# A change to a kernel

A Trainium2 kernel in Tile for eight cores. Each change is traced through the code before it is run; then its result is given, and at the end why.

## The inputs

From the reference program:

~~~python
kernel_name = 'mk_prb_d1_jaxref_r4_402321'
~~~

The reference program's inputs, by name, type and shape, before any split over the cores:

~~~text
L0_attn_x: bfloat16 [2, 4096, 256]
L0_attn_W_el: bfloat16 [256, 24]
L0_attn_b_el: bfloat16 [24]
L0_attn_W_le: bfloat16 [24, 256]
L0_attn_b_le: bfloat16 [256]
L0_ffn_w1: bfloat16 [256, 1024]
L0_ffn_b1: bfloat16 [1024]
L0_ffn_w2: bfloat16 [1024, 256]
L0_ffn_b2: bfloat16 [256]
~~~

## The kernel

This version passes the check below.

~~~python
import math
import ml_dtypes
import numpy as np
import concourse.bass as bass
import concourse.tile as tile
from concourse import mybir
from concourse.libnrt import (
    PhysicalAddress,
    get_dma_mask_from_physical,
    logical_to_physical_core_id,
)
N_CORES = 8
D_MODEL = 256
D_HID = 1024
N_TOK = 8192
TOK = N_TOK // N_CORES
P = 128
NT = TOK // P
NQ = 4
TQ = NT // NQ
NG = NT // 4
QTOK = TQ * P
NB = 24
HB = D_HID // P
CW = D_MODEL + NB
N_WARM = 10
PE = mybir.EngineType.PE
ACT = mybir.EngineType.Activation
DVE = mybir.EngineType.DVE
BF = mybir.dt.bfloat16
F32 = mybir.dt.float32
ALU = mybir.AluOpType
ACTF = mybir.ActivationFunctionType
AX = mybir.AxisListType
POOL = mybir.EngineType.Pool
SP = mybir.EngineType.SP
GOLAY_A = np.array(
    [
        [1, 1, 1, 0, 1, 1, 1, 0, 0, 0, 1, 1],
        [1, 1, 0, 1, 1, 1, 0, 0, 0, 1, 1, 0],
        [1, 0, 1, 1, 1, 0, 0, 0, 1, 1, 0, 1],
        [0, 1, 1, 1, 0, 0, 0, 1, 1, 0, 1, 1],
        [0, 0, 0, 0, 1, 1, 1, 1, 1, 1, 1, 1],
        [1, 1, 1, 1, 0, 0, 0, 0, 0, 0, 0, 0],
        [0, 0, 0, 0, 1, 1, 1, 1, 0, 0, 0, 0],
        [1, 1, 0, 0, 1, 1, 0, 0, 1, 1, 0, 0],
        [1, 0, 1, 0, 1, 0, 1, 0, 1, 0, 1, 0],
        [0, 1, 0, 1, 0, 1, 0, 1, 0, 1, 0, 1],
        [1, 0, 0, 1, 1, 0, 0, 1, 1, 0, 0, 1],
        [0, 1, 1, 0, 0, 1, 1, 0, 0, 1, 1, 0],
    ],
    dtype=np.float32,
)
def input_shard_spec():
    return {}
def _bf16_consts():
    n = np.arange(D_MODEL)
    ang = 2.0 * np.pi * np.outer(n, n) / D_MODEL
    hart = (np.cos(ang) + np.sin(ang)) / 16.0
    hart = hart.reshape(2, P, D_MODEL).transpose(1, 0, 2)
    return np.ascontiguousarray(hart).astype(ml_dtypes.bfloat16)
def _small_consts():
    hmat = np.concatenate([GOLAY_A.T, np.eye(12, dtype=np.float32)], axis=1)
    chk = np.zeros((P, 48), np.float32)
    for t in range(4):
        chk[32 * t : 32 * t + NB, 12 * t : 12 * t + 12] = hmat.T
    packed = np.ascontiguousarray(np.concatenate([np.eye(P), chk], axis=1).astype(ml_dtypes.bfloat16))
    packed = packed.view(np.float32)
    p = np.arange(P)
    e = p[:, None] * 8 + np.arange(8)[None, :]
    sc = np.array([2.0, 4.0, 8.0, 16.0, 32.0])
    inside = e[:, None, :] < (sc * sc)[None, :, None]
    limit = np.where(inside, 0.0, -3.0e38)
    lx = np.log(sc)
    den = 5.0 * np.sum(lx * lx) - np.sum(lx) ** 2
    coef = -(5.0 * lx - np.sum(lx)) / den
    val = e + 1.0
    table = coef[None, :, None] * np.log(val)[:, None, :]
    k = np.stack([p, p + P], axis=1)
    ka = np.abs(np.where(k < 128, k, k - 256)) / 256.0 + 1e-08
    base = np.concatenate([np.pi - ka, np.pi / 2 + ka], axis=1)
    slope = np.concatenate([-1.0 - 0.5 * ka, -1.0 - 0.1 * ka * ka], axis=1)
    quad = np.full((P, 4), -0.2)
    parts = [limit.reshape(P, 40), val, table.reshape(P, 40), base, slope, quad]
    return np.concatenate([packed] + [a.astype(np.float32) for a in parts], axis=1)
def kernel(tc: tile.TileContext, ins: dict, outs: list) -> None:
    nc = tc.nc
    out = outs[0]
    x = ins["L0_attn_x"][:, :, :].rearrange("b s d -> (b s) d")
    hart_d = nc.inline_tensor(_bf16_consts(), name="hart_c")
    cf_np = _small_consts()
    cf_d = nc.inline_tensor(cf_np, name="cf")
    CF = cf_np.shape[1]
    with (
        tc.sbuf_pool(name="sb", bufs=1) as sb,
        tc.psum_pool(name="ps_t", bufs=1) as ps_t,
        tc.psum_pool(name="ps_h", bufs=4) as ps_h,
        tc.psum_pool(name="ps_o", bufs=2) as ps_o,
        tc.psum_pool(name="ps_m", bufs=1) as ps_m,
    ):
        xs = sb.tile([P, 8], BF, name="xs")
        cf = sb.tile([P, CF], F32, name="cf_s")
        xt = [sb.tile([P, n, D_MODEL], BF, name=f"x{i}") for i, n in enumerate((1, 1, TQ, NT - 2 * TQ))]
        def xtile(t):
            return xt[t][:, 0, :] if t < 2 else xt[2][:, t - 2, :] if t < 4 else xt[3][:, t - 4, :]
        def xtiles(a, b):
            return xt[2][:, a - 2 : b - 2, :] if a < 4 else xt[3][:, a - 4 : b - 4, :]
        w1 = [sb.tile([P, 2, D_HID // 2], BF, name=f"w1{i}") for i in range(2)]
        w2 = sb.tile([P, HB, D_MODEL], BF, name="w2")
        hx = sb.tile([P, 2, D_MODEL], BF, name="hx")
        wel = sb.tile([P, 2, NB], BF, name="wel")
        b1r = sb.tile([HB, P], BF, name="b1r")
        belb = sb.tile([P, NB], BF, name="belb")
        w4b = sb.tile([P, D_MODEL], BF, name="w4b")
        w4 = sb.tile([P, D_MODEL], BF, name="w4")
        w1v = ins["L0_ffn_w1"][:, :].rearrange("(c p) h -> p c h", p=P)
        nc.scalar.dma_start(out=xs[:], in_=x[0:4, :].rearrange("r (p e) -> (r p) e", e=8))
        hh = D_HID // 2
        for arm in tc.SwitchCoreId([SP], n=256):
            rank = arm.logical % N_CORES
            xm = x[rank * TOK : (rank + 1) * TOK, :].rearrange("(p t) d -> p t d", t=NT)
            for t in range(TQ):
                nc.sync.dma_start(out=xt[t][:], in_=xm[:, t : t + 1, :])
            nc.sync.dma_start(out=cf[:], in_=cf_d[:, :])
            nc.sync.dma_start(out=xt[2][:], in_=xm[:, TQ : 2 * TQ, :])
            nc.sync.dma_start(out=w1[0][:], in_=w1v[:, :, 0:hh])
            nc.sync.dma_start(out=w1[1][:], in_=w1v[:, :, hh:])
            nc.sync.dma_start(out=xt[3][:], in_=xm[:, 2 * TQ :, :])
        nc.sync.dma_start(out=hx[:], in_=hart_d[:, :, :])
        nc.sync.dma_start(out=w2[:], in_=ins["L0_ffn_w2"][:, :].rearrange("(c p) d -> p c d", p=P))
        nc.sync.dma_start(
            out=belb[:], in_=ins["L0_attn_b_el"][:].rearrange("(o n) -> o n", o=1).broadcast_to([P, NB])
        )
        warm = sb.tile([P, 256], BF, name="warm")
        nc.vector.memset(warm[:], 0.0)
        rowavg = sb.tile([P, P], BF, name="rowavg")
        nc.vector.memset(rowavg[:], 0.0)
        blkavg = sb.tile([P, 4], BF, name="blkavg")
        nc.vector.memset(blkavg[:], 0.0)
        for r in range(4):
            nc.vector.memset(rowavg[32 * r : 32 * r + 32, 32 * r : 32 * r + 32], 1.0 / D_MODEL)
        for b, n in enumerate((1, 2, 8, 32)):
            nc.vector.memset(blkavg[0:n, b : b + 1], 0.25 ** (b + 1))
        ones_b = sb.tile([P, P], BF, name="ones_b")
        nc.vector.memset(ones_b[:], 1.0)
        ones = sb.tile([P, P], F32, name="ones")
        nc.vector.memset(ones[:], 1.0)
        neg_half = sb.tile([P, 4], F32, name="neg_half")
        nc.vector.memset(neg_half[:], -0.5)
        eps = sb.tile([P, 1], F32, name="eps")
        nc.vector.memset(eps[:], 1e-05)
        junk = sb.tile([P, 3], F32, name="junk")
        nc.vector.memset(w4[:], 0.0)
        nc.vector.memset(w4b[:], 0.0)
        bits = [sb.tile([P, 4, 32], BF, name=f"bits{g}") for g in range(NG)]
        for g in range(NG):
            nc.vector.memset(bits[g][:], 1.0)
        nc.gpsimd.dma_start(out=b1r[:], in_=ins["L0_ffn_b1"][:].rearrange("(c p) -> c p", p=P))
        nc.gpsimd.dma_start(out=wel[:], in_=ins["L0_attn_W_el"][:, :].rearrange("(c p) n -> p c n", p=P))
        nc.sync.dma_start(out=w4[0:NB, :], in_=ins["L0_attn_W_le"][:, :])
        for i, b in enumerate(("L0_attn_b_le", "L0_ffn_b2")):
            nc.sync.dma_start(
                out=w4[NB + i : NB + i + 1, :], in_=ins[b][:].rearrange("(o d) -> o d", o=1)
            )
        o = 0
        def cut(n):
            nonlocal o
            o += n
            return cf[:, o - n : o]
        packed = cut(P // 2 + 24).bitcast(BF)
        ident, chk = packed[:, 0:P], packed[:, P : P + 48]
        limit = cut(40).rearrange("p (b e) -> p b e", b=5)
        val = cut(8)
        table = cut(40)
        base, slope, quad = cut(4), cut(4), cut(4)
        pw = ps_o.tile([P, 512], F32, name="po")
        def warm_up(n):
            for _ in range(n):
                nc.tensor.matmul(pw[:, 0:256], lhsT=warm[:, 0:P], rhs=warm[:], start=True, stop=True)
        xnT = [sb.tile([P, 2, n * P], BF, name=f"xnT{q}") for q, n in enumerate((TQ, TQ, 2 * TQ))]
        mv = [sb.tile([P, 2], F32, name=f"mv{t}") for t in range(2)] + [None] * (NT - 2)
        rstd = [sb.tile([P, 1], F32, name=f"rstd{t}") for t in range(2)] + [None] * (NT - 2)
        mv4 = sb.tile([P, 4, 2], F32, name="mv4")
        rstd4 = sb.tile([P, 4], F32, name="rstd4")
        xn = [sb.tile([P, D_MODEL], BF, name=f"xn{t}") for t in range(NT)]
        mv2 = sb.tile([P, 2, 2], F32, name="mv2b")
        rstd2 = sb.tile([P, 2], F32, name="rstd2b")
        for t in range(2, NT):
            m, r, o = (mv2, rstd2, t - 2) if t < 4 else (mv4, rstd4, t - 4)
            mv[t], rstd[t] = m[:, o, :], r[:, o : o + 1]
        bst = [sb.tile([P, 6], F32, name=f"bst{t}") for t in range(NT)]
        def stats(t):
            nc.vector.bn_stats(out=bst[t][:], in_=xtile(t))
        def aggr(t):
            nc.vector.bn_aggr(out=mv[t][:], in_=bst[t][:])
        def root_act(t):
            nc.scalar.activation(
                out=rstd[t][:], in_=mv[t][:, 1:2], func=ACTF.Abs_reciprocal_sqrt, bias=eps[:], scale=1.0
            )
        def root_pool(r, v, n):
            nc.gpsimd.tensor_scalar(out=r, in0=v, scalar1=1e-05, scalar2=None, op0=ALU.add)
            nc.gpsimd.tensor_tensor(out=r, in0=r, in1=neg_half[:, 0:n], op=ALU.pow)
        def root_eps(t):
            nc.vector.tensor_scalar(out=rstd[t], in0=mv[t][:, 1:2], scalar1=1e-05, scalar2=None, op0=ALU.add)
            nc.gpsimd.tensor_tensor(out=rstd[t], in0=rstd[t], in1=neg_half[:, 0:1], op=ALU.pow)
        def norm(t):
            nc.vector.tensor_scalar(
                out=xn[t][:],
                in0=xtile(t),
                scalar1=mv[t][:, 0:1],
                scalar2=rstd[t][:],
                op0=ALU.subtract,
                op1=ALU.mult,
            )
        def new_pt():
            pt = ps_t.tile([P, 1024], BF, name="pt")
            return pt, pt[:, 0 : 2 * QTOK].rearrange("p (c t) -> p c t", c=2)
        def turn(t, ptv):
            tt = t % TQ
            for c in range(2):
                nc.tensor.transpose(ptv[:, c, tt * P : (tt + 1) * P], xn[t][:, c * P : (c + 1) * P], ident)
        pm = ps_m.tile([P, 512], F32, name="pm")
        mean = sb.tile([P, 5], F32, name="mean")
        xl = sb.tile([P, 5, 8], F32, name="xl")
        above = sb.tile([P, 5, 8], BF, name="above")
        hit = sb.tile([P, 5, 8], F32, name="hit")
        hsum = sb.tile([P, 1], F32, name="hsum")
        dd = sb.tile([P, 1], F32, name="dd")
        arg = sb.tile([P, 4], F32, name="arg")
        sn = sb.tile([P, 4], F32, name="sn")
        g = sb.tile([P, 2], F32, name="g")
        def dim_sums():
            pv = pm[:, 0:40].rearrange("p (b e) -> p b e", b=5)
            for b in range(5):
                lhsT = rowavg[:] if b == 4 else blkavg[:, b : b + 1].broadcast_to([P, P])
                n = 4 if b == 0 else 8
                nc.tensor.matmul(pv[:, b, 0:n], lhsT=lhsT, rhs=xs[:, 0:n], start=True, stop=True)
        def dim_means():
            pv = pm[:, 0:40].rearrange("p (b e) -> p b e", b=5)
            nc.vector.tensor_reduce(out=mean[:, 0:1], in_=pv[:, 0, 0:4], axis=AX.X, op=ALU.add)
            nc.vector.tensor_reduce(out=mean[:, 1:5], in_=pv[:, 1:5, :], axis=AX.X, op=ALU.add)
        def dim_mask():
            nc.gpsimd.tensor_tensor(out=xl[:], in0=xs[:].unsqueeze(1).broadcast_to([P, 5, 8]), in1=limit, op=ALU.add)
        def dim_above():
            nc.vector.tensor_tensor(
                out=above[:], in0=xl[:], in1=mean[:].unsqueeze(2).broadcast_to([P, 5, 8]), op=ALU.is_gt
            )
        def dim_count():
            for e in range(8):
                nc.tensor.matmul(pm[:, 40:45], lhsT=ones_b[:], rhs=above[:, :, e], start=e == 0, stop=e == 7)
        def dim_hit():
            nc.vector.tensor_tensor(
                out=hit[:],
                in0=val.unsqueeze(1).broadcast_to([P, 5, 8]),
                in1=pm[:, 40:45].unsqueeze(2).broadcast_to([P, 5, 8]),
                op=ALU.is_equal,
            )
        def dim_fit():
            hf = hit[:].rearrange("p b e -> p (b e)")
            nc.vector.scalar_tensor_tensor(
                out=hf, in0=hf, scalar=1.0, in1=table, op0=ALU.mult, op1=ALU.mult, accum_out=hsum[:]
            )
            nc.tensor.matmul(pm[:, 45:46], lhsT=ones[:], rhs=hsum[:], start=True, stop=True)
        def dim_clip():
            nc.vector.tensor_scalar(out=dd[:], in0=pm[:, 45:46], scalar1=1.0, scalar2=2.0, op0=ALU.max, op1=ALU.min)
        def horner(c0, c1):
            nc.vector.scalar_tensor_tensor(out=arg[:], in0=c0, scalar=dd[:], in1=c1, op0=ALU.mult, op1=ALU.add)
        hTs = [sb.tile([P, HB, n * P], BF, name=f"hT{q}") for q, n in enumerate((TQ, TQ, 2 * TQ))]
        def place(t):
            q = min(t // TQ, 2)
            return q, slice((t - q * TQ) * P, (t - q * TQ + 1) * P)
        def w1_of(hb, c):
            hh = HB // 2
            return w1[hb // hh][:, c, (hb % hh) * P : (hb % hh + 1) * P]
        def mm1_mul(ph, q, hh, ts):
            for i in range(2):
                for c in range(2):
                    nc.tensor.matmul(
                        ph[:, i, ts], lhsT=w1_of(2 * hh + i, c), rhs=xnT[q][:, c, ts], start=c == 0, stop=c == 1
                    )
        def mm1_act(ph, q, hh):
            for i in range(2):
                hb = 2 * hh + i
                nc.scalar.activation(
                    out=hTs[q][:, hb, :], in_=ph[:, i, :], func=ACTF.Gelu, bias=b1t[:, hb : hb + 1], scale=1.0
                )
        def mm1(q, hh):
            ph = ps_h.tile([P, 2, QTOK], F32, name="ph")
            mm1_mul(ph, q, hh, slice(0, QTOK))
            mm1_act(ph, q, hh)
        def mm1_some(ph, per, hbs, ts):
            n = ts.stop - ts.start
            phv = ph[:].rearrange("p a t -> p (a t)").rearrange("p (i t) -> p i t", t=n)
            for hb in hbs:
                for c in range(2):
                    nc.tensor.matmul(
                        phv[:, hb % per, :], lhsT=w1_of(hb, c), rhs=xnT[2][:, c, ts], start=c == 0, stop=c == 1
                    )
            for hb in hbs:
                nc.scalar.activation(
                    out=hTs[2][:, hb, ts], in_=phv[:, hb % per, :], func=ACTF.Gelu, bias=b1t[:, hb : hb + 1], scale=1.0
                )
        def mm1_pair(hh):
            ph = ps_h.tile([P, 2, QTOK], F32, name="ph")
            mm1_some(ph, 2, range(2 * hh, 2 * hh + 2), slice(0, QTOK))
        def mm1_half(t, hf, ph):
            mm1_some(ph, 4, range(4 * hf, 4 * hf + 4), slice((t - 4) * P, (t - 3) * P))
        b1t = sb.tile([P, HB], F32, name="b1t")
        nbel = sb.tile([P, NB], F32, name="nbel")
        hg = sb.tile([P, 2, D_MODEL], BF, name="hg")
        hwg = sb.tile([P, 2, NB], BF, name="hwg")
        cm = sb.tile([P, D_MODEL], BF, name="cm")
        lm = sb.tile([P, 2, NB], BF, name="lm")
        cT = [sb.tile([P, P], BF, name=f"cT{g}") for g in range(NG)]
        def golay(gi):
            b = bits[gi]
            bf = b[:].rearrange("p t n -> p (t n)")
            pl = ps_m.tile([P, 512], F32, name="pm")
            plv = pl[:, 0 : 4 * 32].rearrange("p (t n) -> p t n", n=32)
            for t in range(4):
                q, ts = place(4 * gi + t)
                for c in range(2):
                    nc.tensor.matmul(
                        plv[:, t, 0:NB],
                        lhsT=xnT[q][:, c, ts],
                        rhs=lm[:, c, :],
                        start=c == 0,
                        stop=c == 1,
                    )
            nc.vector.tensor_tensor(
                out=b[:, :, 0:NB],
                in0=plv[:, :, 0:NB],
                in1=nbel[:].unsqueeze(1).broadcast_to([P, 4, NB]),
                op=ALU.is_gt,
            )
            yield
            bT = sb.tile([P, P], BF, name=f"bT{gi}")
            pt = ps_m.tile([P, 512], F32, name="pm")[:, 0 : P // 2].bitcast(BF)
            nc.tensor.transpose(pt, bf, ident)
            nc.vector.tensor_copy(out=bT[:], in_=pt)
            yield
            pk = ps_m.tile([P, 512], F32, name="pm")
            nc.tensor.matmul(pk[:, 0:48], lhsT=bT[:], rhs=chk, start=True, stop=True)
            syn = sb.tile([P, 4, 12], BF, name=f"syn{gi}")
            nc.vector.tensor_scalar(
                out=syn[:].rearrange("p t n -> p (t n)"), in0=pk[:, 0:48], scalar1=0.5, scalar2=None, op0=ALU.is_gt
            )
            wt = sb.tile([P, 4], F32, name=f"wt{gi}")
            yield
            nc.vector.tensor_reduce(out=wt[:], in_=syn[:], axis=AX.X, op=ALU.add)
            yield
            nc.vector.scalar_tensor_tensor(
                out=syn[:],
                in0=wt[:].unsqueeze(2).broadcast_to([P, 4, 12]),
                scalar=3.5,
                in1=syn[:],
                op0=ALU.is_le,
                op1=ALU.mult,
            )
            yield
            nc.vector.tensor_tensor(out=b[:, :, 0:12], in0=b[:, :, 0:12], in1=syn[:], op=ALU.not_equal)
            yield
            pt = ps_m.tile([P, 512], F32, name="pm")[:, 0 : P // 2].bitcast(BF)
            nc.tensor.transpose(pt, bf, ident)
            nc.vector.tensor_copy(out=cT[gi][:], in_=pt)
            yield
        def mm2_hb(t, dst, hb, start, stop=False):
            q, ts = place(t)
            nc.tensor.matmul(dst, lhsT=hTs[q][:, hb, ts], rhs=w2[:, hb, :], start=start, stop=stop)
        COLS = (slice(0, D_MODEL // 2), slice(D_MODEL // 2, D_MODEL))
        def mm2_lin(t, dst):
            q, ts = place(t)
            nc.tensor.matmul(dst, lhsT=xnT[q][:, 0, ts], rhs=cm[:], start=False, stop=False)
            for d in range(2):
                nc.tensor.matmul(dst[:, COLS[d]], lhsT=xnT[q][:, 1, ts], rhs=cm[:, COLS[1 - d]], start=False, stop=False)
        def mm2_fix(t, dst, start, stop, d=slice(0, D_MODEL)):
            r = slice(32 * (t % 4), 32 * (t % 4) + 32)
            nc.tensor.matmul(dst, lhsT=cT[t // 4][r, :], rhs=w4[r, d], start=start, stop=stop)
        chunks = [(0, 2)] + [(t, t + 1) for t in range(2, NT)]
        osb = [sb.tile([P, b - a, D_MODEL], BF, name=f"o{a}") for a, b in chunks]
        otile = [osb[k][:, t - a, :] for k, (a, b) in enumerate(chunks) for t in range(a, b)]
        def new_po():
            return ps_o.tile([P, TQ, D_MODEL], F32, name="po")
        def add_x(t, po):
            nc.vector.tensor_tensor(out=otile[t], in0=po[:, t % TQ, :], in1=xtile(t), op=ALU.add)
        def mm2_rest(t, po):
            dst = po[:, t % TQ, :]
            mm2_lin(t, dst)
            for hb in range(HB):
                mm2_hb(t, dst, hb, False, hb == HB - 1)
        t0, t1 = slice(0, P), slice(P, 2 * P)
        with tc.manual_schedule(engines={PE, ACT, DVE, POOL}):
            nc.scalar.activation(out=junk[:, 0:1], in_=eps[:], func=ACTF.Abs_reciprocal_sqrt)
            warm_up(N_WARM)
            dim_sums()
            warm_up(6)
            stats(0)
            aggr(0)
            root_act(0)
            dim_means()
            stats(1)
            dim_mask()
            norm(0)
            aggr(1)
            root_act(1)
            dim_above()
            pt0, ptv0 = new_pt()
            turn(0, ptv0)
            nc.scalar.copy(out=xnT[0][:, :, t0], in_=ptv0[:, :, t0])
            nc.scalar.activation(out=junk[:, 1:2], in_=eps[:], func=ACTF.Sin)
            dim_count()
            warm_up(1)
            stats(2)
            norm(1)
            turn(1, ptv0)
            dim_hit()
            aggr(2)
            root_pool(rstd[2], mv[2][:, 1:2], 1)
            phs0 = [ps_h.tile([P, 2, QTOK], F32, name="ph") for hh in range(HB // 2)]
            mm1_mul(phs0[0], 0, 0, t0)
            dim_fit()
            ptb = pm[:, 256 : 256 + HB // 2].bitcast(BF)
            nc.tensor.transpose(ptb, b1r[:], ident[0:HB, 0:HB])
            mm1_mul(phs0[1], 0, 1, t0)
            stats(3)
            nc.vector.tensor_copy(out=xnT[0][:, :, t1], in_=ptv0[:, :, t1])
            dim_clip()
            aggr(3)
            horner(quad, slope)
            root_eps(3)
            horner(arg[:], base)
            nc.scalar.activation(out=sn[:], in_=arg[:], func=ACTF.Sin, scale=1.0)
            nc.scalar.activation(out=junk[:, 2:3], in_=eps[:], func=ACTF.Gelu)
            nc.gpsimd.tensor_tensor(out=g[:], in0=sn[:, 0:2], in1=sn[:, 2:4], op=ALU.mult)
            nc.vector.tensor_copy(out=b1t[:], in_=ptb)
            norm(2)
            norm(3)
            for hh in range(2):
                mm1_mul(phs0[hh], 0, hh, t1)
                mm1_act(phs0[hh], 0, hh)
            mm1_mul(phs0[2], 0, 2, slice(0, QTOK))
            mm1_act(phs0[2], 0, 2)
            pt1, ptv1 = new_pt()
            turn(2, ptv1)
            mm1_mul(phs0[3], 0, 3, slice(0, QTOK))
            mm1_act(phs0[3], 0, 3)
            hwp = pm[:, 64 : 64 + 2 * NB].rearrange("p (c n) -> p c n", c=2)
            for kb in range(2):
                for jb in range(2):
                    nc.tensor.matmul(
                        hwp[:, kb, :],
                        lhsT=hx[:, jb, kb * P : (kb + 1) * P],
                        rhs=wel[:, jb, :],
                        start=jb == 0,
                        stop=jb == 1,
                    )
            nc.vector.tensor_copy(out=xnT[1][:, :, t0], in_=ptv1[:, :, t0])
            turn(3, ptv1)
            for kb in range(2):
                nc.vector.tensor_scalar(
                    out=hg[:, kb, :], in0=hx[:, kb, :], scalar1=g[:, kb : kb + 1], scalar2=None, op0=ALU.mult
                )
            nc.vector.tensor_copy(out=xnT[1][:, :, t1], in_=ptv1[:, :, t1])
            nc.vector.tensor_tensor(
                out=hwg[:], in0=hwp, in1=g[:].unsqueeze(2).broadcast_to([P, 2, NB]), op=ALU.mult
            )
            def filtered(dst, src, blocks):
                for jb in range(blocks):
                    for kb in range(2):
                        nc.tensor.matmul(
                            dst[:, jb, :],
                            lhsT=hx[:, kb, jb * P : (jb + 1) * P],
                            rhs=src[:, kb, :],
                            start=kb == 0,
                            stop=kb == 1,
                        )
            ph4 = new_po()
            mm1_mul(ph4, 1, 0, t0)
            pc = new_po()
            filtered(pc, hg, 1)
            mm1_mul(ph4, 1, 0, t1)
            lmp = pm[:, 128 : 128 + 2 * NB].rearrange("p (c n) -> p c n", c=2)
            filtered(lmp, hwg, 2)
            ph5 = new_pt()[0][:].bitcast(F32).rearrange("p (i t) -> p i t", i=2)
            mm1_mul(ph5, 1, 1, slice(0, QTOK))
            mm1_act(ph5, 1, 1)
            mm1_act(ph4, 1, 0)
            nc.gpsimd.tensor_scalar(out=nbel[:], in0=belb[:], scalar1=-1.0, scalar2=None, op0=ALU.mult)
            stats(4)
            nc.vector.tensor_copy(out=lm[:], in_=lmp)
            stats(5)
            aggr(4)
            aggr(5)
            root_pool(rstd4[:, 0:2], mv4[:, 0:2, 1], 2)
            for r in (32, 64):
                nc.gpsimd.tensor_copy(out=w4[r : r + 32, :], in_=w4[0:32, :])
            nc.vector.tensor_copy(out=cm[:], in_=pc[:, 0, :])
            g0 = golay(0)
            next(g0)
            po = new_po()
            def mm2_both(hb):
                for t in range(2):
                    mm2_hb(t, po[:, t, :], hb, hb == 0 and t == 0)
            mm1(1, 2)
            mm2_both(0)
            stats(6)
            stats(7)
            next(g0)
            aggr(6)
            aggr(7)
            root_pool(rstd4[:, 2:4], mv4[:, 2:4, 1], 2)
            for dst in (w4[96:128, :], w4b[32:64, :]):
                nc.gpsimd.tensor_copy(out=dst, in_=w4[0:32, :])
            norm(4)
            norm(5)
            for hb in range(1, 4):
                mm2_both(hb)
            next(g0)
            mm1(1, 3)
            next(g0)
            next(g0)
            next(g0)
            mm2_both(4)
            pt4, ptv4 = new_pt()
            turn(4, ptv4)
            turn(5, ptv4)
            nc.vector.tensor_copy(out=xnT[2][:, :, 0:QTOK], in_=ptv4)
            mm2_both(5)
            mm2_both(6)
            norm(6)
            next(g0)
            norm(7)
            mm2_both(7)
            mm2_lin(0, po[:, 0, :])
            pt6 = ps_m.tile([P, 512], F32, name="pm")[:, 0:QTOK].bitcast(BF).rearrange("p (c t) -> p c t", c=2)
            turn(6, pt6)
            mm2_lin(1, po[:, 1, :])
            turn(7, pt6)
            nc.vector.tensor_copy(out=xnT[2][:, :, QTOK:], in_=pt6)
            po2 = new_po()
            po3 = new_pt()[0][:].bitcast(F32).rearrange("p (c d) -> p c d", c=2)
            mm2_fix(0, po[:, 0, :], False, False)
            mm2_fix(2, po2[:, 0, :], True, False)
            mm2_fix(3, po3[:, 1, :], True, False)
            nc.tensor.matmul(po[:, 1, :], lhsT=cT[0][:], rhs=w4b[:], start=False, stop=True)
            for t in range(2):
                add_x(t, po)
            mm2_lin(2, po2[:, 0, :])
            for hb in range(4):
                mm2_hb(2, po2[:, 0, :], hb, False)
            mm1_pair(0)
            g1 = golay(1)
            next(g1)
            mm1_pair(1)
            next(g1)
            for hb in range(4, HB):
                mm2_hb(2, po2[:, 0, :], hb, False, hb == HB - 1)
            next(g1)
            next(g1)
            mm1_pair(2)
            next(g1)
            next(g1)
            add_x(2, po2)
            mm2_rest(3, po3)
            next(g1)
            add_x(3, po3)
            mm1_pair(3)
            acc = [ps_h.tile([P, 2, QTOK], F32, name="ph") for _ in range(2)]
            phl = [ps_h.tile([P, 2, QTOK], F32, name="ph") for _ in range(2)]
            pmw = ps_m.tile([P, 512], F32, name="pm")[:].rearrange("p (c d) -> p c d", c=2)
            ptw = new_pt()[0][:].bitcast(F32).rearrange("p (c d) -> p c d", c=2)
            pos = [new_po(), new_po()]
            halves = {6: (pmw, ptw), 7: acc}
            def half(t, i):
                return halves[t][i][:, 0, 0 : D_MODEL // 2]
            for t in range(4, 6):
                mm2_fix(t, pos[t - 4][:, t % TQ, :], True, False)
            for t, i in ((6, 0), (7, 0), (6, 1), (7, 1)):
                mm2_fix(t, half(t, i), True, False, COLS[i])
            def mm2_cols(t, i, between=lambda: None):
                q, ts = place(t)
                dst, d = half(t, i), COLS[i]
                for c in range(2):
                    nc.tensor.matmul(dst, lhsT=xnT[q][:, c, ts], rhs=cm[:, COLS[i ^ c]], start=False, stop=False)
                for hb in range(HB):
                    if hb == 3:
                        between()
                    nc.tensor.matmul(dst, lhsT=hTs[q][:, hb, ts], rhs=w2[:, hb, d], start=False, stop=hb == HB - 1)
                nc.vector.tensor_tensor(out=otile[t][:, d], in0=dst, in1=xtile(t)[:, d], op=ALU.add)
            mm2_rest(4, pos[0])
            add_x(4, pos[0])
            for hf in range(2):
                mm1_half(6, hf, phl[hf])
            mm2_rest(5, pos[1])
            add_x(5, pos[1])
            mm1_half(7, 0, phl[0])
            mm2_cols(6, 0, lambda: mm1_half(7, 1, phl[1]))
            mm2_cols(6, 1)
            mm2_cols(7, 0)
            mm2_cols(7, 1)
        groups = [[(1, 8)]] * 3 + [[(1, 4), (4, 8)]] * 4
        parts = [(k, lo, hi) for k in range(len(chunks)) for lo, hi in groups[k]]
        recv = [
            sb.tile([P, hi - lo, chunks[k][1] - chunks[k][0], D_MODEL], BF, name=f"recv{k}_{lo}") for k, lo, hi in parts
        ]
        outv = out[:, :, :].rearrange("b s d -> (b s) d").rearrange("(r p t) d -> p r t d", r=N_CORES, p=P)
        with tc.collective(
            replica_groups=[list(range(N_CORES))], shared_outs=[r[:] for r in recv], sems=len(parts)
        ) as cc:
            for arm in tc.SwitchCoreId([POOL, SP], n=256):
                rank = arm.logical % N_CORES
                phys0 = logical_to_physical_core_id(arm.logical - rank, arm.node_id_4, trn_type="TRN2")
                pa0 = PhysicalAddress.from_phys(phys0, node_id=arm.node_id_4)
                if rank == 0:
                    cc.wait_entry_barrier(synchronizes=[r[:] for r in recv])
                    for i, (k, lo, hi) in enumerate(parts):
                        a, b = chunks[k]
                        if lo == 1:
                            nc.sync.dma_start(out=outv[:, 0, a:b, :], in_=osb[k][:])
                        cols = COLS if a >= 6 else (slice(0, D_MODEL),)
                        n_in = 0
                        for r in range(lo, hi):
                            ps = logical_to_physical_core_id(arm.logical - rank + r, arm.node_id_4, trn_type="TRN2")
                            n_in += bin(get_dma_mask_from_physical(ps, phys0)).count("1")
                        cc.wait_inc(cc.sems[i], n_in * len(cols), acquire=[recv[i][:]])
                        nc.sync.dma_start(out=outv[:, lo:hi, a:b, :], in_=recv[i][:])
                else:
                    mask = get_dma_mask_from_physical(arm.pa.phys, phys0)
                    for i, (k, lo, hi) in enumerate(parts):
                        if not lo <= rank < hi:
                            continue
                        for d in COLS if chunks[k][0] >= 6 else (slice(0, D_MODEL),):
                            cc.remote_dma(
                                recv[i][:, rank - lo, :, d],
                                osb[k][:, :, d],
                                remote_sem=cc.sems[i],
                                pid=pa0.pnc,
                                routing_id=pa0.rid,
                                dma_engine_mask=mask,
                            )
~~~

## The check

Each version is built for the chip and then run in the instruction-level simulator with its race detector on. The run must end, and the outputs must be finite and agree with the reference within bounds. A version can fail by a data race, a semaphore race, a deadlock, NaN or inf, wrong values, a read of memory that it has not written, or a refusal by the build. The simulator fills memory that was never written with NaN and refuses most reads of bytes that still belong to an earlier tile. Tile gives a tile its slot at its first write; tiles of one tag take their slots in the order in which the code first writes them, while other ready work may be reordered; a deadlock over slots is found when the kernel is built. The race detector takes semaphore waits and drains, with what follows from them, as order. Queue order serves between TensorE's matmuls and transposes, except in the row-tile case below; on another engine it does not order a compute instruction's write after an earlier compute instruction's read, whatever the distance. It also counts as data races, when nothing orders them, two engines on one PSUM bank and 32-partition quadrant, reads included; two matmuls from different row tiles of one tiling mode into one bank and quadrant; and two Pool instructions in which different Q7 cores both read or both write the same 16 partitions, the cores being counted from each operand's start partition. A wait on an engine's compute instruction covers its earlier compute instructions. Most reads of SBUF or PSUM bytes last written under another tensor's name are refused, padding included.

## Change 1, to the kernel above

~~~diff
--- before.py
+++ after.py
@@ -373,6 +373,39 @@
             nc.tensor.matmul(dst, lhsT=xnT[q][:, 0, ts], rhs=cm[:], start=False, stop=False)
             for d in range(2):
                 nc.tensor.matmul(dst[:, COLS[d]], lhsT=xnT[q][:, 1, ts], rhs=cm[:, COLS[1 - d]], start=False, stop=False)
+        uv = [sb.tile([P, 2, QTOK], BF, name=f"uv{i}") for i in range(2)]
+        sd = sb.tile([P, 2, P], BF, name="sd")
+        res = [sb.tile([P, TQ, D_MODEL], F32, name=f"res{i}") for i in range(2)]
+        def butterfly(dst, src):
+            for c, op in enumerate((ALU.add, ALU.subtract)):
+                nc.gpsimd.tensor_tensor(out=dst[:, c, :], in0=src[:, 0, :], in1=src[:, 1, :], op=op)
+        def filter_pair(i, dst):
+            for tt in range(TQ):
+                for c in range(2):
+                    nc.tensor.matmul(
+                        dst[:, tt, COLS[c]],
+                        lhsT=uv[i][:, c, tt * P : (tt + 1) * P],
+                        rhs=sd[:, c, :],
+                        start=True,
+                        stop=True,
+                    )
+        def filter_sum(i, src, step):
+            h = D_MODEL // 2
+            if step == 0:
+                a = 2 + 2 * i
+                nc.vector.scalar_tensor_tensor(
+                    out=res[i][:].rearrange("p t (c d) -> p t c d", c=2),
+                    in0=src[:, :, 0:h].unsqueeze(2).broadcast_to([P, TQ, 2, h]),
+                    scalar=0.5,
+                    in1=xtiles(a, a + 2).rearrange("p t (c d) -> p t c d", c=2),
+                    op0=ALU.mult,
+                    op1=ALU.add,
+                )
+            else:
+                r = res[i][:, :, COLS[step - 1]]
+                nc.vector.scalar_tensor_tensor(
+                    out=r, in0=src[:, :, h:], scalar=0.5 if step == 1 else -0.5, in1=r, op0=ALU.mult, op1=ALU.add
+                )
         def mm2_fix(t, dst, start, stop, d=slice(0, D_MODEL)):
             r = slice(32 * (t % 4), 32 * (t % 4) + 32)
             nc.tensor.matmul(dst, lhsT=cT[t // 4][r, :], rhs=w4[r, d], start=start, stop=stop)
@@ -382,10 +415,10 @@
         def new_po():
             return ps_o.tile([P, TQ, D_MODEL], F32, name="po")
         def add_x(t, po):
-            nc.vector.tensor_tensor(out=otile[t], in0=po[:, t % TQ, :], in1=xtile(t), op=ALU.add)
+            r = res[(t - 2) // TQ][:, t % TQ, :] if 2 <= t < 6 else xtile(t)
+            nc.vector.tensor_tensor(out=otile[t], in0=po[:, t % TQ, :], in1=r, op=ALU.add)
         def mm2_rest(t, po):
             dst = po[:, t % TQ, :]
-            mm2_lin(t, dst)
             for hb in range(HB):
                 mm2_hb(t, dst, hb, False, hb == HB - 1)
         t0, t1 = slice(0, P), slice(P, 2 * P)
@@ -488,19 +521,21 @@
             nc.gpsimd.tensor_scalar(out=nbel[:], in0=belb[:], scalar1=-1.0, scalar2=None, op0=ALU.mult)
             stats(4)
             nc.vector.tensor_copy(out=lm[:], in_=lmp)
+            nc.vector.tensor_copy(out=cm[:], in_=pc[:, 0, :])
             stats(5)
-            aggr(4)
-            aggr(5)
-            root_pool(rstd4[:, 0:2], mv4[:, 0:2, 1], 2)
+            butterfly(uv[0], xnT[1][:])
             for r in (32, 64):
                 nc.gpsimd.tensor_copy(out=w4[r : r + 32, :], in_=w4[0:32, :])
-            nc.vector.tensor_copy(out=cm[:], in_=pc[:, 0, :])
             g0 = golay(0)
             next(g0)
             po = new_po()
             def mm2_both(hb):
                 for t in range(2):
                     mm2_hb(t, po[:, t, :], hb, hb == 0 and t == 0)
+            aggr(4)
+            aggr(5)
+            root_pool(rstd4[:, 0:2], mv4[:, 0:2, 1], 2)
+            butterfly(sd, cm[:].rearrange("p (c d) -> p c d", c=2))
             mm1(1, 2)
             mm2_both(0)
             stats(6)
@@ -525,6 +560,7 @@
             turn(4, ptv4)
             turn(5, ptv4)
             nc.vector.tensor_copy(out=xnT[2][:, :, 0:QTOK], in_=ptv4)
+            butterfly(uv[1], xnT[2][:, :, 0:QTOK])
             mm2_both(5)
             mm2_both(6)
             norm(6)
@@ -537,6 +573,8 @@
             mm2_lin(1, po[:, 1, :])
             turn(7, pt6)
             nc.vector.tensor_copy(out=xnT[2][:, :, QTOK:], in_=pt6)
+            fp = ps_h.tile([P, 2, QTOK], F32, name="ph")
+            filter_pair(0, fp)
             po2 = new_po()
             po3 = new_pt()[0][:].bitcast(F32).rearrange("p (c d) -> p c d", c=2)
             mm2_fix(0, po[:, 0, :], False, False)
@@ -545,22 +583,29 @@
             nc.tensor.matmul(po[:, 1, :], lhsT=cT[0][:], rhs=w4b[:], start=False, stop=True)
             for t in range(2):
                 add_x(t, po)
-            mm2_lin(2, po2[:, 0, :])
+            filter_sum(0, fp, 0)
             for hb in range(4):
                 mm2_hb(2, po2[:, 0, :], hb, False)
             mm1_pair(0)
             g1 = golay(1)
             next(g1)
+            filter_sum(0, fp, 1)
+            filter_sum(0, fp, 2)
             mm1_pair(1)
             next(g1)
+            fq = new_po()
+            filter_pair(1, fq)
             for hb in range(4, HB):
                 mm2_hb(2, po2[:, 0, :], hb, False, hb == HB - 1)
+            filter_sum(1, fq, 0)
             next(g1)
             next(g1)
+            filter_sum(1, fq, 1)
             mm1_pair(2)
             next(g1)
             next(g1)
             add_x(2, po2)
+            filter_sum(1, fq, 2)
             mm2_rest(3, po3)
             next(g1)
             add_x(3, po3)
~~~

### Trace

1. Hunks in order.
 - Definitions: SBUF tiles `uv0/uv1` [P,2,256] BF, `sd` [P,2,128] BF and `res0/res1` [P,2,256] F32, plus `butterfly` (Pool), `filter_pair` (PE) and `filter_sum` (DVE).
 - `add_x` takes `res` for t=2..5, and `mm2_rest` loses `mm2_lin`.
 - The `cm` copy moves up. `butterfly(uv[0])` enters before the w4 copies, and `aggr(4)`, `aggr(5)` and `root_pool` move below `next(g0)`. `butterfly(sd)` follows.
 - `butterfly(uv[1])` enters after the first xnT[2] copy.
 - `fp` takes tag `ph`, with `filter_pair(0, fp)`.
 - `mm2_lin(2, …)` goes, `fq` takes tag `po`, and six `filter_sum` calls are spread out.

2. Is the algebra the same? Write cm = [A|B] and let x0, x1 be the two xnT halves. The old `mm2_lin` gives columns 0:128 = x0A + x1B and columns 128:256 = x0B + x1A.
 - The new u = x0+x1, v = x0−x1, S = A+B, D = A−B give uS = x0A+x0B+x1A+x1B and vD = x0A−x0B−x1A+x1B.
 - Half of uS+vD is x0A+x1B, and half of uS−vD is x0B+x1A.
 - `filter_pair` puts uS in columns 0:128 (c=0) and vD in 128:256 (c=1). Step 0 adds 0.5uS to both halves of x, step 1 adds 0.5vD to `COLS[0]`, and step 2 adds −0.5vD to `COLS[1]`. The signs and scales agree.

3. Which tokens does each buffer hold?
 - i=0: uv[0] comes from xnT[1], tokens 2 and 3; a=2, so `xtiles(2,4)` is xt[2][:,0:2].
 - i=1: uv[1] comes from xnT[2][:, :, 0:256], tokens 4 and 5; a=4, so `xtiles(4,6)` is xt[3][:,0:2].
 - `add_x` takes index (t−2)//2: t=2,3 give res0 and t=4,5 give res1, with row t%2. Tokens 0 and 1 keep `mm2_lin` and x; tokens 6 and 7 go through `mm2_cols`, which keeps its own cm matmuls and x. No token counts the filter or the residual twice or not at all.

4. Does losing `mm2_lin` leave a group without a start? po2 is opened by `mm2_fix(2, po2[:, 0, :], True, False)`, po3 by `mm2_fix(3, …, True, False)` and pos by `mm2_fix(t, …, True, False)`. The hb matmuls then accumulate and hb=7 stops. The one removed block opened nothing.

5. Four `start=True` matmuls share a bank in `filter_pair`: tt=0 c=0, tt=0 c=1, tt=1 c=0, tt=1 c=1. Each clears the whole bank's bits. The Trainium skill's PSUM page says that only bits are cleared and data stays; each output is one complete matmul over disjoint columns, so no partial sum is lost. [P,2,256] F32 is 2 KiB, one bank, and every written column is one of the 512.

6. Do `ph` slots wait in a circle? The order is phs0[0..3], mm1(1,2), mm1(1,3), fp, pairs 0 to 3, acc, phl, over four slots.
 - fp needs a phs0 slot, freed by an early `mm1_act`.
 - Before pair 3 is written, fp is released by `filter_sum(0, fp, 2)`, which stands after the first `next(g1)`. That DVE work needs only PE work issued before pair 1.
 - acc and phl follow the pairs, whose Gelu reads come earlier.
 Every release precedes its waiter in the code.

7. Tag `po`, two slots: pw, ph4, pc, po, po2, fq, pos0, pos1.
 - po2 takes the slot that po does not hold, ph4's or pc's; both are last read earlier, by `mm1_act(ph4, 1, 0)` and the cm copy.
 - fq takes po's slot: the last reads are `add_x(0)` and `add_x(1)`, before `filter_sum(0, fp, 0)`, while fq is written after the second `next(g1)`.
 - pos0 and pos1 need po2 and fq released, by `add_x(2, po2)` and `filter_sum(1, fq, 2)`, both ahead of the first pos `mm2_fix`.
 No cycle arises.

8. Pool order: nbel, uv0 (two), w4 copies to 32 and 64, root_pool of columns 0:2, sd (two), root_pool of columns 2:4, two more copies, uv1 (two).
 - Does any wait on something behind it? uv0 needs both xnT[1] copies; sd needs cm; uv1 needs the DVE copy of xnT[2], which follows turn(4) and turn(5), norm(4) and norm(5), and so only the earlier root_pool.
 - On cores, each butterfly starts every operand at partition 0 over 128 partitions, so core k touches the same rows of uv, sd, xnT and cm each time. Its neighbours, the offset w4 copies, share no bytes with it but write the same partitions with other cores, starting at 32, 64 and 96; nbel and the same copies are such a pair in the version before the change, which passes.

9. Moved aggregation: mv4[:, 0:2] is written by `aggr(4)` and `aggr(5)` before the moved `root_pool`; norm(4) and norm(5) read rstd4 later still. stats(6) and stats(7) use other bst tiles. The cm copy follows `filtered(pc, hg, 1)`, so pc is written first.

10. Collisions and row tiles: fp and fq are read by DVE only after their four matmuls, and PE's work meanwhile goes to other tiles' banks. `filter_pair` is K=128 and alone in its bank. The 32-row fix matmul into po2 is followed by full-array ones, another tiling mode.

11. Operands: each `filter_sum` has one PSUM input and one SBUF input, inside the limit of one PSUM tensor input per VectorE instruction. Pool touches SBUF only. The SBUF inputs start at partition 0. Steps 1 and 2 overwrite res in place, element on element, and Tile orders the steps.

12. Is step 0's shape legal? out and in1 are [P,2,2,128] and fold to 512 contiguous elements. in0 is `broadcast_to([P, TQ, 2, h])` with free steps 256, 0, 1, which cannot fold: three free dims. The other `scalar_tensor_tensor` calls have at most two, as in `syn` [P,4,12]. The Trainium skill's DVE operand page names a three-pattern 3-D layout that carries no immediate, while this call carries 0.5. The layout of `scalar_tensor_tensor` is not given, so the suspicion neither closes nor becomes a failure: a refusal by the build stays possible.

13. Space: uv 2 KiB, sd 0.5 KiB and res 4 KiB add 6.5 KiB per partition. The large tiles (x 4, w1 16, w2 4, hT 16, recv about 28 KiB) leave the total far below 208 KiB.

14. Precision: u, v, S and D gain a bf16 rounding, near 2^-9 relative, in a filter whose output ends in bf16 anyway. The sum is fp32 in PSUM and in res. Only a slight growth of error is expected.

15. Weighing: order, slots, values and first writes all close. The riskiest new access for a pass is fq's use of po's slot, closed by `add_x(t, po)` standing earlier. The one open risk is the three-free-dim in0 of step 0, which would make the build refuse. The forecast is a pass, with that refusal as the main alternative.

Verdict before the run: it passes the check (chance of passing: 66 in 100).

### Result

The version was refused by the build.

~~~text
AssertionError: scalar_tensor_tensor: in0 lowers to [[512, 128], [256, 2], [0, 2], [1, 128]], which has 3 free dimensions of more than one element; the compiler back end takes at most two besides the partition dimension (contiguous dimensions merge: slice or rearrange the operand so that they do, or issue one scalar_tensor_tensor per outer index) (the compiler back end: "ScalarTensorTensor instruction requires 2D or 3D inputs")
~~~

## Trying a fix

Step 12 named this fault. The message's [256, 2], [0, 2], [1, 128] are that step's P-wide in0 at step == 0, three free dimensions against two allowed. A repair issues one instruction per column half, dropping the stride-0 dimension; steps 1 and 2 already have two.

~~~diff
--- before.py
+++ after.py
@@ -394,12 +394,13 @@
             if step == 0:
                 a = 2 + 2 * i
-                nc.vector.scalar_tensor_tensor(
-                    out=res[i][:].rearrange("p t (c d) -> p t c d", c=2),
-                    in0=src[:, :, 0:h].unsqueeze(2).broadcast_to([P, TQ, 2, h]),
-                    scalar=0.5,
-                    in1=xtiles(a, a + 2).rearrange("p t (c d) -> p t c d", c=2),
-                    op0=ALU.mult,
-                    op1=ALU.add,
-                )
+                for d in COLS:
+                    nc.vector.scalar_tensor_tensor(
+                        out=res[i][:, :, d],
+                        in0=src[:, :, 0:h],
+                        scalar=0.5,
+                        in1=xtiles(a, a + 2)[:, :, d],
+                        op0=ALU.mult,
+                        op1=ALU.add,
+                    )
             else:
                 r = res[i][:, :, COLS[step - 1]]
~~~

Each half now has out, in0 and in1 of shape [P, 2, 128], two free dimensions, and both halves still receive 0.5uS plus x. The two instructions write disjoint columns of res and only read the PSUM tile, so values and slots stay as traced. No space is added. The remaining risk is a second fault behind the refusal, such as an ordering race on Pool or a bank collision; the traced order shows none. Chance of passing: 87 in 100.

The patched version passed the check.

The run confirms that splitting step 0 by column half satisfies the build and that the check then passes; the patched version was not run on a chip. The patch cures the fault: the same sums are formed, and the butterfly filter stays whole. It gives up the single broadcast instruction, issuing two per pair. Splitting by token in `filter_sum` would also leave two free dimensions.

## Why change 1 failed

Free dimensions merge only where the outer step equals the inner step times the inner count, and `scalar_tensor_tensor` takes at most two after merging; the build's message states that limit. Before the change `add_x` added the residual through `tensor_tensor`, and the kernel's own calls stayed within the limit: `dim_fit` flattens `hit` first, and the broadcast of `wt` in `golay` has no further dimension inside it.

On a chip. The build refuses this version, so no program exists and nothing reaches a chip.

The trace in hindsight. Step 12 counted the free dimensions correctly, then left the refusal merely "possible", and step 15 ranked it below a pass. The three-pattern layout it cited is given in the Trainium skill's DVE operand page for `s3s3d3_tt` and licenses no third free dimension here. The exact limit comes from the message. Printed code hinted at it, since the new call was the only `scalar_tensor_tensor` with three.

Step 13 has a wrong number: `w1` is two tiles of [P, 2, 512] BF, 4 KiB per partition together, not 16. The conclusion on space does not change. The deciding steps 2, 6, 7 and 8 hold on recounting. The failing version never ran, but the patched version keeps those lines and passed.

To carry over. When a change gives an input of `scalar_tensor_tensor` a new shape, with or without a broadcast, merge its free dimensions by hand and count those of more than one element: more than two left besides the partition dimension is refused by the build, as this message states.
